# Causal multi-head attention with conditionally executed top-2 mixture-of-experts layers

A Trainium2 kernel in raw Bass, and a series of changes to it. Each change is traced through the code, then its result is given.

Each engine walks one event plan: a prologue, eight batches of four head groups, and an epilogue. TensorE computes row-maximum units (`s`) ahead of the score groups (`st`). The maxima are finished by `mfin`, transposed through `misc` by `mtr`, and written by ScalarE into rows 96 to 107 of `q_stack`, so that the score matmul reads them together with the projected queries. Projections go from ScalarE through `parts` and `part_dram` back into `q_stack` and `k_stack` by DMAs on the sync queue. Semaphores order the engines: `misc_full` and `misc_free` hand over the shared bank, `s_full` and `max_done` the three `s_bank` banks, `st_full` and `exp_done` the score banks, and `part3_ready`, `parts_out` and `stack_in` the projection path; the expert layers run only when a flag computed from the gate counts asks for them.

## The inputs

The reference program's inputs, by name, type and shape:

~~~text
L0_attn_x: float32 [8, 1024, 256]
L0_attn_Wq: float32 [256, 256]
L0_attn_bq: float32 [256]
L0_attn_Wkv: float32 [512, 256]
L0_attn_bkv: float32 [512]
L0_attn_Wo: float32 [256, 256]
L0_attn_bo: float32 [256]
L0_ffn_gate_w: float32 [8, 256]
L0_ffn_w1: float32 [8, 256, 256]
L0_ffn_b1: float32 [8, 256]
L0_ffn_w2: float32 [8, 256, 256]
L0_ffn_b2: float32 [8, 256]
~~~

## The kernel

This version passes the check below. Parts that the changes do not touch are left out, as marked.

~~~python
import concourse.bass as bass
from concourse import mybir
from collections import namedtuple
from contextlib import ExitStack
FP32 = mybir.dt.float32
BF16 = mybir.dt.bfloat16
INT32 = mybir.dt.int32
ALU = mybir.AluOpType
ACT = mybir.ActivationFunctionType
AX = mybir.AxisListType
B, S, D = 8, 1024, 256
H, HD = 16, 16
HG, NG = 4, 4
P = 128
TB = S // P
NT = B * TB
DC = D // P
CW = 512
CT = CW // P
NCH = B * S // CW
TOP2_EARLY = (B - 1) * TB - CT
LOADS = 4
E = 8
CAP = int(1.25 * B * S / E)
EPS = 1e-5
KROWS = 6 * HD
MPARTS = 3
MROWS = MPARTS * HG
VW = HD + 1
BIG = 3.0e38
NU = 48
TOP2_OPS = 12
NGRP = NU // HG
RUNS = ((0, 3, 0), (3, 2, 1), (5, 1, 2))
STACK_DMAS = len(RUNS) + sum(times for _, times, _ in RUNS)
PLACE = {
    "v": (5, 9, 18, 21), "otr3": (1, 12), "qk3": (15, 24), "x_norm": (8, 24), "xt": (27, 30, 38, 44),
    "bo": (8, 20, 28, 36), "ont": (1, 10, 20, 30), "wo": (7, 16, 25, 36), "otr0": (13, 33), "qk0": (4, 23),
    "otr1": (0, 9), "qk1": (5, 26), "gate0": (4, 19, 23, 31, 36),
    "otr2": (1, 9), "qk2": (5, 22), "gate1": (4, 18, 26, 31, 37),
    "end": (24, 26, 29, 32, 35), "top2": 17, "before": ((12, 17), (12, 28)), "xload": 0, "top0": (2, 4), "count0": 2,
    "total0": 7, "pro_qk": (4, 14, 26, 35, 44, 53), "pro_before": (6, 16),
    "mtr": ((33, 40), (39, 42), (14, 40), (14, 42)),
}
NORM_STEP = 1
NORM_LAG = 9
Q2_LAG, Q3_LAG = 3, 5
MFIN_PARTS = (4, 5)
OEV_AT = 0
EARLY = 15
def group_shape(g):
    if g < CT:
        return 0, g, g * P, True
    jb = g - CT
    return 1, jb, max(0, jb - CT) * P, jb >= CT
def score_banks():
    place, n = {}, 0
# ... lines 58 to 64 left out
SCORE_BANKS, NSB = score_banks()
def exps_through(g):
    return SCORE_BANKS[g, HG - 1][0] + 1
def exps_before(i):
    return i - 2 if i >= 3 else max(j for j in range(NSB) if j % 3 == i) + 1 - NSB
def max_units():
    full = [(ib, h, 0, CW, False) for ib in range(CT, TB) for h in range(HG)]
    diag = [(ib, h, ib // CT * CW, (ib % CT + 1) * P, True) for ib in range(TB) for h in range(HG)]
    out = diag[:len(full)]
    for f, d in zip(full, diag[len(full):]):
        out += [f, d]
    return out
MAX_UNITS = max_units()
HALF_UNITS = (CT * HG, NU)
PIECES = {what: ((0, True, (0, 1)),) for what in ("v", "qk", "wo")}
LAST_QUARTERS = range(2, 4)
WARM = (26, 20, 1)
def step_plan(hg, prev, nxt, spec):
    extra, early = {}, {}
    def put(u, *events):
        extra.setdefault(u, []).extend(events)
    def norm_jobs(kind, c, u):
        for t in range(CT):
            put(u + NORM_STEP * t, ("lnstat", kind, c, t))
            put(u + NORM_LAG + NORM_STEP * t, ("lnnorm", kind, c, t))
        put(u + NORM_STEP * CT - NORM_STEP + 1, ("lnaggr", kind, c))
    def project():
        hq = (hg + NG - 1) % NG
        for c, u in enumerate(PLACE[f"qk{hq}"]):
            put(u, ("use", "qk", hq, c))
            put(u + Q2_LAG, ("q2", hq, c))
            put(u + Q3_LAG, ("q3", hq, c))
    def heads_out():
        hq = (hg + NG - 1) % NG
        for c, u in enumerate(PLACE[f"otr{hq}"]):
            put(u, ("use", "otr", hq, c))
    def gate_jobs(c):
        norm, *units = PLACE[f"gate{c}"]
        norm_jobs("last", c, norm)
        for u, job in zip(units, (("xg", c, 0), ("xg", c, 1), ("lg", c), ("lt", c, "last"))):
            put(u, ("use",) + job)
    if hg > 0 or prev:
        heads_out()
    if prev if hg == 0 else nxt:
        project()
    if hg == 0:
        if prev:
            for j, u in enumerate(PLACE["v"]):
                put(u, ("use", "v", j))
        if nxt:
            for c, u in enumerate(PLACE["x_norm"]):
                norm_jobs("next", c, u)
            for i, u in enumerate(PLACE["xt"]):
                put(u, ("use", "xt", i // 2, i % 2))
    if hg == 1:
        for i, u in enumerate(PLACE["bo"]):
            put(u, ("bo", i))
        if prev:
            for j in range(4):
                put(PLACE["ont"][j], ("use", "ont", j))
                put(PLACE["wo"][j], ("use", "wo", j, "last"))
# ... lines 126 to 139 left out
            put(PLACE["total0"], ("use", "total0"))
    if hg == NG - 1 and not nxt:
        for u, job in zip(PLACE["end"], (("otr", 3, 0), ("ont", 0), ("wo", 0, "this"), ("ont", 1),
                                                 ("wo", 1, "this"))):
            put(u, ("use",) + job)
        put(PLACE["end"][-1] + 2, ("outs", 0))
        norm_jobs("this", 0, NU - 1 - NORM_LAG - NORM_STEP * (CT - 1))
        put(PLACE["top2"], ("top2",))
    mid = {}
    for u, events in list(extra.items()):
        for e in events:
            if e[0] == "use" and e[1] in PIECES:
                for back, half, quarters in PIECES[e[1]]:
                    place = mid if half else early
                    place.setdefault(u - back, []).append(("piece", quarters) + e[1:])
    if hg < NG - 1 or nxt:
        for c in range(2):
            for k in range(MFIN_PARTS[c]):
                put(HALF_UNITS[c] - EARLY + k, ("mfin", c, k))
            put(PLACE["mtr"][hg][c], ("use", "mtr", c))
    plan = []
    for g in range(NGRP):
        for h in range(HG):
            plan.append(("st", g, h))
            if h == 0 and not (hg == 0 and not prev and g < 2):
                plan.append(("pv", (g - 2) % NGRP))
            if h == OEV_AT and g in (1, CT + 1) and not (hg == 0 and not prev and g == 1):
                plan.append(("oev", int(g == 1)))
            plan += mid.get(HG * g + h, [])
            u = HG * g + h + EARLY
            ahead = 1 + u // NU
            if hg + ahead < NG or nxt:
                plan.append(("s", ahead, u % NU))
            plan += early.get(HG * g + h, []) + extra.get(HG * g + h, [])
    return [(hg,) + e for e in plan]
def batch_plan(prev, nxt, spec):
    return [e for hg in range(NG) for e in step_plan(hg, prev, nxt, spec)]
def prologue_plan(spec):
    def project(hq, c):
        return [(3, "use", "qk", hq, c), (3, "q2", hq, c), (3, "q3", hq, c)]
    def norm(c):
        return ([(3, "lnstat", "next", c, t) for t in range(CT)] + [(3, "lnaggr", "next", c)]
                + [(3, "lnnorm", "next", c, t) for t in range(CT)])
    def turn(c):
        return [(3, "use", "xt", c, j) for j in range(2)]
    def ones(*which):
        return [(3, "ones", i) for i in which]
    plan = [(3, "warm", WARM[0])] + norm(0) + turn(0) + norm(1) + [(3, "weights",)] + ones(0) + project(0, 0) + turn(1)
    plan += ones(*range(1, NG)) + project(0, 1)
    plan += [(3, "use", "v", j) for j in range(4)] + [(3, "warm", WARM[1])]
    jobs = {}
    for i, u in enumerate(PLACE["pro_qk"]):
        parts = [(3, "piece", (k,), "qk", 1 + i // 2, i % 2) for k in range(3)]
        for job, at in zip(parts + project(1 + i // 2, i % 2), (u - 3, u - 2, u - 1, u, u + 6, u + 8)):
            jobs.setdefault(at, []).append(job)
    if spec:
        for c, u in enumerate(PLACE["pro_before"]):
            jobs.setdefault(u, []).append((3, "use", "lg0", c))
            jobs.setdefault(u + 2, []).append((3, "use", "lt0", c))
    for u in range(NU + EARLY):
        for c in range(2):
            if u == HALF_UNITS[c]:
                plan += [(3, "mfin", c, k) for k in range(MFIN_PARTS[c])]
            if u == HALF_UNITS[c] + 6:
                plan.append((3, "use", "mtr", c))
        plan.append((3, "s", 1 + u // NU, u % NU))
        now = jobs.get(u, [])
        plan += now if any(job[1] in ("use", "piece") for job in now) else now + [(3, "warm", WARM[2])]
    return plan
def epilogue_plan():
    def use(*a):
        return (0, "use") + a
    def side(*a):
        return (0, "side") + a
    def late(*a):
        return (0, "late") + a
    def pair_stats(j):
        return [(0, "lnstat", "pair", 1, t) for t in (2 * j, 2 * j + 1)] + [(0, "lnaggr", "pair", j)]
    def pair_norm(j):
        return [(0, "lnnorm", "pair", 1, t) for t in (2 * j, 2 * j + 1)]
# ... lines 220 to 224 left out
WALK_SEMS = ("misc_full", "misc_free", "stats_ready", "rstd_ready", "rstd_sum", "xn_ready", "rest_ready",
# ... lines 226 to 229 left out
BATCH = {"last": -1, "pair": -1, "this": 0, "next": 1}
def count(plan, kind):
    return sum(e[1] == kind for e in plan)
def make_sections(spec):
# ... lines 234 to 242 left out
PLANS = [make_sections(spec) for spec in (False, True)]
def walk(sig, handle):
    for plan, times, b0, start in PLANS[sig.spec][0]:
        for i in range(times):
            seen = {k: start[k] + i * count(plan, k) for k in start}
            for hg, kind, *a in plan:
                def n(k, more=0):
                    return seen[k] + more
                handle(sig, b0 + i, n, hg, kind, *a)
                if kind in seen:
                    seen[kind] += 1
def wait(eng, sem, value):
    if not isinstance(value, int) or value > 0:
        eng.wait_ge(sem, value)
def program(nc, x, wqk_t, wv_t, wo_t, bqk, bv, bo, gate_t, w1_t, b1, w2_t, b2, out):
    with ExitStack() as ctx:
        ctx.enter_context(nc.allow_non_contiguous_dma(reason="biases and gate columns"))
        def sb(name, shape, dt=FP32):
            return ctx.enter_context(nc.sbuf_tensor(name, shape, dt))
        def pb(name):
            return ctx.enter_context(nc.psum_tensor(name, [P, CW], FP32))
        def sem(name):
            return ctx.enter_context(nc.semaphore(name))
# ... lines 266 to 307 left out
        def gate_tables(wide, narrow):
            return ([w[:, 0:NT * E].rearrange("p (t e) -> p t e", e=E) for w in wide]
                    + [narrow[:, i * NT:(i + 1) * NT].rearrange("p (t e) -> p t e", e=1) for i in range(2)])
# ... lines 311 to 317 left out
        hidden = moe_space[:, 2048:3072].rearrange("p (c t) -> p c t", c=DC)
        hidden_e = moe_space[:, 3072:4096].rearrange("p (c t) -> p c t", c=DC)
        y_e = moe_space[:, 4096:5120].rearrange("p (t f) -> p t f", t=CT)
        st_bank = [pb(f"st{i}") for i in range(3)]
        s_bank = [pb(f"s{i}") for i in range(3)]
        o_bank = pb("o_bank")
        misc = pb("misc")
        side_bank = s_bank[0]
        late_bank = s_bank[1:]
        o_t_late = moe_space[:, 5120:5632].rearrange("p (c t) -> p c t", c=DC)
        prologue_ring = (misc, *st_bank)
        def use_bank(b, n):
            return misc if b >= 0 else prologue_ring[n("use") % len(prologue_ring)]
        misc16 = misc[:, :].bitcast(BF16)
        part_dram = nc.dram_tensor("part_dram", [NG, 2, 3, HG * HD, S], BF16, kind="Internal").ap()
        weights_in = sem("weights_in")
        gate_weight_in = sem("gate_weight_in")
        bias_scaled = sem("bias_scaled")
        consts_ready = sem("consts_ready")
        consts_step = sem("consts_step")
        x_in = [sem(f"x_in{i}") for i in range(LOADS)]
        max_rows_ready = sem("max_rows_ready")
        first, again = (Walk(spec, [sem(f"parts_out{i}_{run}") for i in range(2)],
                             [sem(f"stack_in{i}_{run}") for i in range(NG)],
                             *(sem(f"{name}_{run}") for name in WALK_SEMS))
                        for run, spec in (("first", True), ("again", False)))
        engine_idle = sem("engine_idle")
        x_again = sem("x_again")
        out_again = sem("out_again")
        counted = sem("counted")
        totalled = sem("totalled")
        total_taken = sem("total_taken")
        flag_ready = sem("flag_ready")
        baton = [sem(f"baton{i}") for i in range(2)]
        moe_weights_in = [sem(f"moe_weights_in{i}") for i in range(2)]
        wait_passed = {name: sem(f"wait_passed_{name}") for name in ("sync", "gpsimd")}
        WEIGHT_DMAS = 6
        CONSTS = 2
        STACK_IN = 16 * STACK_DMAS
        GATE_TURNS, CHUNK_TURNS, EXPERT_TURNS = 3, 5, 5
        TURNS = CHUNK_TURNS + E * EXPERT_TURNS
        def lin(b, k, c):
            return b * k + c
        def passed(eng, name):
            eng.sem_inc(wait_passed[name], 1)
        def x_tiles(t0, n):
            return x_all[:, bass.ds(t0, n), :]
        def row_out(t, width):
            return misc[:, t * width:(t + 1) * width]
        def vector_stats(t, tile):
            nc.vector.bn_stats(stats[:, t, :], x_tiles(tile, 1)[:, 0, :])
        def vector_aggregate(eng, tiles=range(CT)):
            eng.drain()
            for t in tiles:
                last = nc.vector.bn_aggr(mean_var[:, t, :], stats[:, t, :])
            return last
        def vector_normalise(t, tile, dst=xn):
            return nc.vector.tensor_scalar(dst[:, t, :], x_tiles(tile, 1)[:, 0, :], mean_var[:, t, 0:1],
                                           rstd[:, t:t + 1], ALU.subtract, ALU.mult)
        def pool_rstd(eng, fenced, value, t0=0, t1=CT):
            nc.gpsimd.tensor_scalar_add(rstd[:, t0:t1], mean_var[:, t0:t1, 1], EPS).then_inc(fenced, 1)
            eng.wait_ge(fenced, value)
            return nc.gpsimd.tensor_tensor(rstd[:, t0:t1], rstd[:, t0:t1], neg_half[:, t0:t1], ALU.pow)
        moe_rstd_sum = [sem(f"moe_rstd_sum{i}") for i in range(2)]
        def tensor_gate_logits(bank, xt):
            for dc in range(DC):
                for t in range(CT):
                    last = nc.tensor.matmul(bank[32 * t:32 * t + 32, 0:P], w_gate[:, dc, :],
                                            xt[:, dc, t * P:(t + 1) * P], start=dc == 0, stop=dc == DC - 1)
            return last
        def tensor_transpose_tiles(dst, src, t0):
            for dc in range(DC):
                for t in range(2):
# ... lines 391 to 394 left out
        def pair_view(bank):
            return bank[:, :].rearrange("p (c t) -> p c t", c=DC)
        def logits_view(bank):
            return bank[:, 0:P].rearrange("p (t e) -> p t e", t=CT)[:, :, 0:E]
        def moe_value(c, e, turn):
            if e is None:
                return c * TURNS + (GATE_TURNS + turn)
            return c * TURNS + (e * EXPERT_TURNS + (GATE_TURNS + CHUNK_TURNS + turn))
        def if_flag(eng, i, value, body):
            eng.wait_ge(flag_ready, value)
            with eng.If(eng.value_load(flag[0:1, i:i + 1], min_val=0, max_val=1) > 0):
                body()
            with eng.Else():
                eng.nop()
        def moe_experts(eng, layer, gate, chunk, expert):
# ... lines 410 to 416 left out
            eng.wait_ge(baton[layer], GATE_TURNS + NCH * TURNS)
        def run(eng, attention, moe, idle, ready, between=lambda: None):
            attention(first)
            idle()
            def redo():
                ready()
                moe(0)
                attention(again)
            def general():
                if_flag(eng, 0, 2, redo)
                between()
                if_flag(eng, 1, 3, lambda: moe(1))
            if_flag(eng, 2, 2, general)
        block = ctx.enter_context(nc.Block())
        @block.sync
        def _(eng):
            def load_x(chunk, landed):
                eng.dma_start(x_tiles(chunk * CT, CT), x[chunk * CT:(chunk + 1) * CT, :, :].rearrange("t p d -> p t d"))\
                   .then_inc(landed, 16)
            for k in range(LOADS):
                load_x(k, x_in[k])
            def moe_sync(layer):
                def expert(c, e):
                    eng.wait_ge(baton[layer], moe_value(c, e, 0))
                    passed(eng, "sync")
                    for dst, src in ((w1_e, w1_t[bass.ds(e, 1), :, :].rearrange("e (c p) f -> p (e c) f", p=P)),
                                     (w2_e, w2_t[bass.ds(e, 1), :, :].rearrange("e (c p) f -> p (e c) f", p=P)),
                                     (b1_e, b1[bass.ds(e, 1), :].rearrange("e (c p) -> p (e c)", p=P)),
                                     (b2_e, b2[bass.ds(e, 1), :].partition_broadcast(P))):
                        eng.dma_start(dst, src).then_inc(moe_weights_in[layer], 16)
                moe_experts(eng, layer, None, None, expert)
            def handle(sig, b, n, hg, kind, *a):
                if kind == "q3":
                    hq, c = a
                    m = (4, hq if hg == 0 else hq + NG)
                    eng.wait_ge(sig.part3_ready, lin(b, 2 * m[0], 2 * m[1] + c + 1))
                    if c == 0:
                        wait(eng, sig.stack_in[hq], lin(b, STACK_IN, 0 if hg == 0 else STACK_IN))
                    for qk in range(2):
                        eng.dma_start(part_dram[hq, qk, :, :, c * CW:(c + 1) * CW].rearrange("k p c -> p k c"),
                                      parts[qk * HG * HD:(qk + 1) * HG * HD, c, :, :]).then_inc(sig.parts_out[c], 16)
                    if b < 0 and hq == 0:
                        eng.wait_ge(sig.parts_out[c], 32)
                        landed, cols = (sig.first_half_in, sig.stack_in[0])[c], slice(c * CW, (c + 1) * CW)
                        for r, times, part in RUNS:
                            rows = slice(r * HD, (r + times) * HD)
                            eng.dma_start(q_stack[rows, hq, :, cols],
                                          part_dram[hq, 0, 0:times, :, cols].rearrange("k (d h) c -> (k d) h c", h=HG))\
                               .then_inc(landed, 16)
                            for copy in range(times):
                                rows = slice((r + copy) * HD, (r + copy + 1) * HD)
                                eng.dma_start(k_stack[rows, hq, :, cols],
                                              part_dram[hq, 1, part, :, cols].rearrange("(d h) c -> d h c", h=HG))\
                                   .then_inc(landed, 16)
                    elif c == 1:
                        for half in range(2):
                            eng.wait_ge(sig.parts_out[half], lin(b, 32 * m[0], 32 * m[1] + 32))
                        wait(eng, sig.pv_done, lin(b, NGRP * m[0], NGRP * (m[1] - 3)))
                        for r, times, part in RUNS:
                            rows = slice(r * HD, (r + times) * HD)
                            eng.dma_start(q_stack[rows, hq, :, :].rearrange("r h c -> r (h c)"),
                                          part_dram[hq, 0, 0:times, :, :].rearrange("k (d h) c -> (k d) (h c)", h=HG))\
                               .then_inc(sig.stack_in[hq], 16)
                            for copy in range(times):
                                rows = slice((r + copy) * HD, (r + copy + 1) * HD)
                                eng.dma_start(k_stack[rows, hq, :, :].rearrange("r h c -> r (h c)"),
                                              part_dram[hq, 1, part, :, :].rearrange("(d h) c -> d (h c)", h=HG))\
                                   .then_inc(sig.stack_in[hq], 16)
                elif kind == "xload":
                    if b + 2 < B:
# ... lines 487 to 489 left out
                elif kind == "outs":
# ... lines 491 to 493 left out
                    else:
                        eng.wait_ge(sig.misc_free, n("use", 1))
                    eng.dma_start(out[(B - 1) * TB + t0:(B - 1) * TB + t0 + tiles, :, :].rearrange("t p d -> p t d"),
                                  x_tiles((B - 1) * TB + t0, tiles)).then_inc(sig.out_written, 16)
                elif kind == "out":
                    eng.wait_ge(sig.misc_free, n("use", 1))
                    eng.dma_start(out[bass.ds(b * TB - TB, TB), :, :].rearrange("t p d -> p t d"),
                                  x_tiles(b * TB - TB, TB)).then_inc(sig.out_written, 16)
            def attention(sig):
                walk(sig, handle)
                eng.wait_ge(sig.out_written, 16 * (B + 2))
            def ready():
                eng.wait_ge(engine_idle, 3)
                for chunk in range(NCH):
                    load_x(chunk, x_again)
            def moe(layer):
                moe_sync(layer)
                if layer == 1:
                    eng.dma_start(out.rearrange("t p d -> p t d"), x_all[:, :, :]).then_inc(out_again, 16)
                    eng.wait_ge(out_again, 16)
# ... lines 514 to 538 left out
            def moe_pool(layer):
                def chunk(c, turn):
                    eng.wait_ge(baton[layer], turn(1))
                    passed(eng, "gpsimd")
                    pool_rstd(eng, moe_rstd_sum[layer], c + 1).then_inc(baton[layer], 1)
                moe_experts(eng, layer, None, chunk, lambda c, e: eng.nop())
# ... lines 545 to 575 left out
            def attention(sig):
                nc.gpsimd.sem_inc(sig.misc_free, 1)
                walk(sig, handle)
            def idle():
                eng.drain().then_inc(engine_idle, 1)
            run(eng, attention, moe_pool, idle, lambda: None)
        @block.scalar
        def _(eng):
# ... lines 584 to 592 left out
                def gate():
                    eng.wait_ge(baton[layer], 1)
                    _, work, left, _, _ = tables[layer]
                    nc.scalar.activation(work, left, ACT.Exp).then_inc(baton[layer], 1)
                def chunk(c, turn):
                    eng.wait_ge(baton[layer], turn(4))
                    for dc in range(DC):
                        last = nc.scalar.activation(xg_t[:, dc, :], st_bank[dc][:, :], ACT.Copy)
                    last.then_inc(baton[layer], 1)
                def expert(c, e):
                    eng.wait_ge(baton[layer], moe_value(c, e, 1))
                    for fc in range(DC):
                        nc.scalar.activation(hidden[:, fc, :], st_bank[fc][:, :], ACT.Identity,
                                             bias=b1_e[:, fc:fc + 1])
                    eng.drain()
                    nc.scalar.activation(hidden_e, hidden, ACT.Exp, scale=-1.0).then_inc(baton[layer], 1)
                moe_experts(eng, layer, gate, chunk, expert)
            def evict(sig, b, n, hg, what, *a):
# ... lines 611 to 614 left out
                if what == "v":
                    j = a[0]
                    nc.scalar.activation(v_aug[:, 2 * j:2 * j + 2, :, 0:HD],
                                         bank[:, :].rearrange("p (t h d) -> p t h d", t=2, d=HD), ACT.Copy)\
                        .then_inc(sig.misc_free, 1)
                elif what == "qk":
                    hq, c = a
                    m = hq if hg == 0 else hq + NG
                    wait(eng, sig.parts_out[c], lin(b, 32 * NG, 32 * m))
                    wait(eng, sig.part3_ready, lin(b, 2 * NG, 2 * m + c))
                    for dst in (qk32[:, :], parts[:, c, 0, :]):
                        last = nc.scalar.activation(dst, bank[:, :], ACT.Identity, bias=qk_bias[:, hq:hq + 1],
                                                    scale=qk_scale[:, :])
                    last.then_inc(sig.misc_free, 1)
                elif what == "xt":
                    c, j = a
                    t0 = c * CW + 2 * j * P
                    nc.scalar.activation(x_t[:, :, t0:t0 + 2 * P], pair_view(bank), ACT.Copy).then_inc(sig.misc_free, 1)
                elif what == "xg":
                    j = a[1]
                    nc.scalar.activation(xg_t[:, :, 2 * j * P:2 * (j + 1) * P], pair_view(bank), ACT.Copy)\
                        .then_inc(sig.misc_free, 1)
                elif what in ("lg", "lg0"):
                    nc.scalar.activation(lg_t[:, :], bank[:, 0:P], ACT.Copy).then_inc(sig.misc_free, 1)
                elif what == "lt":
                    nc.scalar.activation(logits[1][:, bass.ds(b * TB + (a[0] * CT + BATCH[a[1]] * TB), CT), :],
                                         logits_view(bank), ACT.Copy).then_inc(sig.misc_free, 1)
                elif what == "lt0":
                    nc.scalar.activation(logits[0][:, bass.ds(b * TB + (a[0] * CT + TB), CT), :], logits_view(bank),
                                         ACT.Copy).then_inc(sig.misc_free, 1)
                elif what == "ont":
                    for dc in range(DC):
                        last = nc.scalar.activation(o_t[:, dc, :], bank[:, dc * 2 * P:(dc + 1) * 2 * P],
                                                    ACT.Identity, bias=v_bias[:, dc:dc + 1])
                    last.then_inc(sig.misc_free, 1)
                elif what == "mtr":
                    c, hm = a[0], (hg + 1) % NG
                    rows = slice(KROWS, KROWS + MROWS)
                    nc.scalar.activation(q_stack[rows, hm, :, c * CW:(c + 1) * CW],
                                         bank[rows, :].rearrange("p (o c) -> p o c", o=1)
                                         .to_broadcast([MROWS, HG, CW]), ACT.Copy)\
                        .then_inc(sig.misc_free, 1)
            def handle(sig, b, n, hg, kind, *a):
                if kind == "st":
# ... lines 659 to 668 left out
                elif kind == "oev":
                    c = a[0]
                    eng.wait_ge(sig.pv_done, lin(b, NGRP * NG, NGRP * hg + (CT, 0)[c]))
                    nc.scalar.activation(o_raw[:, c * CW:(c + 1) * CW], o_bank[:, :], ACT.Copy).then_inc(sig.o_out, 1)
                elif kind == "use":
                    evict(sig, b, n, hg, *a)
# ... lines 675 to 679 left out
                                                     ACT.Copy)
                    elif what == "lg":
                        taken = nc.scalar.activation(lg_t[:, :], side_bank[:, 0:P], ACT.Copy)
                    else:
                        taken = nc.scalar.activation(logits[1][:, (B - 1) * TB:(B - 1) * TB + CT, :], logits_view(side_bank),
                                                     ACT.Copy)
                    taken.then_inc(sig.side_free, 1)
                elif kind == "late" and a[1] == "ont":
                    eng.wait_ge(sig.late_full, 1)
                    for dc in range(DC):
                        last = nc.scalar.activation(o_t_late[:, dc, :], late_bank[0][:, dc * 2 * P:(dc + 1) * 2 * P],
                                                    ACT.Identity, bias=v_bias[:, dc:dc + 1])
                    last.then_inc(sig.late_free, 1)
                elif kind == "weights":
                    eng.wait_ge(bias_scaled, 1)
            def idle():
                eng.drain().then_inc(engine_idle, 1)
            run(eng, lambda sig: walk(sig, handle), moe_scalar, idle, lambda: None)
        @block.vector
        def _(eng):
            for bank in st_bank + s_bank + [o_bank, misc]:
                nc.vector.memset(bank[:, :], 0.0)
            eng.drain().then_inc(consts_ready, 1)
            def top2_op(given, table, t0, t1, k):
                vec = nc.vector
                chosen, work, left, top, best = (part[:, t0:t1, :] for part in table)
                wide = lambda ap: ap.to_broadcast([P, t1 - t0, E])
                given = given[:, t0:t1, :]
                of, to = ((given, chosen), (left, work))[k // 6]
                eng.drain()
                if k % 6 == 0:
                    vec.tensor_reduce(top[:, :, 0], of, AX.X, ALU.max)
                elif k % 6 == 1:
                    vec.tensor_tensor(work, of, wide(top), ALU.is_equal)
                elif k % 6 == 2:
                    vec.tensor_tensor(work, work, wide(rank[:, :, :]), ALU.mult)
                elif k % 6 == 3:
                    vec.tensor_reduce(best[:, :, 0], work, AX.X, ALU.max)
                elif k % 6 == 4:
                    vec.tensor_tensor(to, work, wide(best), ALU.is_equal)
                elif k == 5:
                    vec.scalar_tensor_tensor(out=left, in0=chosen, scalar=-BIG, in1=given, op0=ALU.mult, op1=ALU.add)
                else:
                    vec.tensor_tensor(chosen, chosen, work, ALU.add)
            def top2(layer, t0, t1):
                for k in range(TOP2_OPS):
                    top2_op(logits[layer], tables[layer], t0, t1, k)
            def count_chosen(chosen):
                eng.drain()
                nc.vector.tensor_reduce(counts[:, :], chosen.rearrange("p t e -> p e t"), AX.X, ALU.add)\
                    .then_inc(counted, 1)
            def keep(layer, taken):
                nc.vector.tensor_scalar(kept[:, layer, :], misc[:, 0:E], float(CAP), None, ALU.is_le).then_inc(taken, 1)
            def decide(i, layers):
                eng.drain()
                nc.vector.tensor_reduce(any_kept[:, :], kept[:, layers, :].rearrange("p l e -> p (l e)"), AX.X, ALU.max)
                eng.drain()
                nc.vector.tensor_copy(flag[:, i:i + 1], any_kept[:, :]).then_inc(flag_ready, 1)
            def moe_vector(layer):
                vec = nc.vector
                chosen, work, left, top, best = tables[layer]
                wide = lambda ap: ap.to_broadcast([P, NT, E])
                def gate():
# ... lines 743 to 756 left out
                    eng.drain()
                    vec.tensor_scalar(work, work, 0.5, None, ALU.mult).then_inc(baton[layer], 1)
                def chunk(c, turn):
                    eng.wait_ge(baton[layer], turn(0))
# ... lines 761 to 768 left out
                def expert(c, e):
                    eng.wait_ge(baton[layer], moe_value(c, e, 2))
                    vec.tensor_scalar(hidden_e, hidden_e, 1.0, None, ALU.add)
                    eng.drain()
                    vec.reciprocal(hidden_e, hidden_e)
                    eng.drain()
                    vec.tensor_tensor(hidden, hidden, hidden_e, ALU.mult).then_inc(baton[layer], 1)
                    eng.wait_ge(baton[layer], moe_value(c, e, 4))
                    for j in range(2):
                        vec.tensor_tensor(y_e[:, 2 * j:2 * j + 2, :],
                                          s_bank[j][:, :].rearrange("p (t d) -> p t d", t=2),
                                          b2_e.to_broadcast([P, 2, D]), ALU.add)
                    eng.drain()
                    for t in range(CT):
                        tile = x_tiles(c * CT + t, 1)[:, 0, :]
                        last = vec.scalar_tensor_tensor(out=tile, in0=y_e[:, t, :],
                                                        scalar=weight[:, bass.ds(c * (CT * E) + e + t * E, 1)],
                                                        in1=tile, op0=ALU.mult, op1=ALU.add)
                    last.then_inc(baton[layer], 1)
# ... lines 788 to 903 left out
            def idle():
                eng.drain().then_inc(engine_idle, 1)
            def ready():
                eng.wait_ge(engine_idle, 3)
                top2(0, 0, NT)
                eng.drain()
                eng.wait_ge(x_again, 16 * NCH)
# ... lines 911 to 925 left out
        def _(eng):
# ... lines 927 to 935 left out
                def expert(c, e):
                    eng.wait_ge(baton[layer], moe_value(c, e, 0))
                    eng.wait_ge(moe_weights_in[layer], c * (64 * E) + e * 64 + 64)
                    for fc in range(DC):
                        for dc in range(DC):
                            last = nc.tensor.matmul(st_bank[fc][:, :], w1_e[:, dc, fc * P:(fc + 1) * P],
                                                    xg_t[:, dc, :], start=dc == 0, stop=dc == DC - 1)
                    last.then_inc(baton[layer], 1)
                    eng.wait_ge(baton[layer], moe_value(c, e, 3))
                    for t in range(CT):
                        for fc in range(DC):
                            last = nc.tensor.matmul(s_bank[t // 2][:, t % 2 * D:(t % 2 + 1) * D],
                                                    hidden[:, fc, t * P:(t + 1) * P], w2_e[:, fc, :],
                                                    start=fc == 0, stop=fc == DC - 1)
                    last.then_inc(baton[layer], 1)
                moe_experts(eng, layer, None, chunk, expert)
            def total_counts():
                return nc.tensor.matmul(misc[:, 0:E], v_aug[:, 0, 0, HD:VW].to_broadcast([P, P]), counts[:, :],
                                        start=True, stop=True)
            def value_out(bank, heads, quarters=range(4)):
                for t, dc in (divmod(k, DC) for k in quarters):
                    last = nc.tensor.matmul(bank[:, t * D:(t + 1) * D], heads[:, dc, t * P:(t + 1) * P],
                                            w_o[:, dc, :], start=dc == 0, stop=dc == DC - 1)
                return last
            def value_rows(bank, j, quarters):
                for t, dc in (divmod(k, DC) for k in quarters):
                    t0 = (2 * j + t) * P
                    last = nc.tensor.matmul(bank[:, t * D:(t + 1) * D], x_t[:, dc, t0:t0 + P],
                                            w_v[:, dc, :], start=dc == 0, stop=dc == DC - 1)
                return last
            def project(bank, hq, c, quarters):
                for half, dc in (divmod(k, DC) for k in quarters):
                    cols = slice(half * CW // 2, (half + 1) * CW // 2)
                    last = nc.tensor.matmul(bank[:, cols], w_qk[:, dc, hq, :], x_t[:, dc, c * CW:(c + 1) * CW][:, cols],
                                            start=dc == 0, stop=dc == DC - 1)
                return last
            def quarter(bank, what, a, quarters):
                if what == "v":
                    return value_rows(bank, a[0], quarters)
                if what == "qk":
                    return project(bank, *a, quarters)
                return value_out(bank, o_t, quarters)
            v_taken, xt_taken = {}, {}
            def bank_taken(sig, b, n, what, a):
                if b >= 0 or what == "lt0":
                    eng.wait_ge(sig.misc_free, n("use", 1))
                else:
                    wait(eng, sig.misc_free, n("use", 1) + 1 - len(prologue_ring))
                    if what in ("qk", "v", "lg0"):
                        eng.wait_ge(sig.misc_free, xt_taken[a[0] // 2 if what == "v" else a[-1]])
            def fill(sig, b, n, hg, what, *a):
                bank = use_bank(b, n)
# ... lines 988 to 1024 left out
                    for t in range(CT):
                        last = nc.tensor.matmul(bank[KROWS:KROWS + MROWS, t * P:(t + 1) * P],
                                                max_parts[:, :, :, :].rearrange("p k h t -> p (k h) t")[:, :, c * CT + t],
                                                ident16[:, :], start=True, stop=True)
                last.then_inc(sig.misc_full, 1)
            def handle(sig, b, n, hg, kind, *a):
                if kind == "st":
                    g, h = a
                    qc, jb, off, _ = group_shape(g)
                    u = HG * g + h
                    if u == 0:
                        if b == 0 and hg == 0:
                            eng.wait_ge(max_rows_ready, MPARTS + 1)
                            eng.wait_ge(sig.misc_free, n("use", 1))
                        eng.wait_ge(sig.stack_in[hg], lin(b, STACK_IN, STACK_IN))
                    i, part, share, width = SCORE_BANKS[g, h]
                    if part == 0:
                        wait(eng, sig.exp_done, lin(b, NSB * NG, NSB * hg + exps_before(i)))
                    score = nc.tensor.matmul(st_bank[i % 3][:, part * width:(part + 1) * width],
                                     k_stack[0:KROWS + MROWS, hg, h, jb * P:(jb + 1) * P],
                                     q_stack[0:KROWS + MROWS, hg, h, qc * CW + off:(qc + 1) * CW],
                                     start=True, stop=True)
                    if part == share - 1:
                        score.then_inc(sig.st_full, 1)
                elif kind == "s":
                    ahead, u = a
                    hm = (hg + ahead) % NG
                    ib, h, j0, width, _ = MAX_UNITS[u]
                    if u == 0 and b < 0 and ahead == 1:
                        eng.wait_ge(sig.first_half_in, STACK_IN)
                    elif u == (HALF_UNITS[0] if b < 0 and ahead == 1 else 0):
                        eng.wait_ge(sig.stack_in[hm], lin(b, STACK_IN, STACK_IN * (1 + (hg + ahead) // NG)))
                    wait(eng, sig.max_done, lin(b, NU * NG, NU * (hg + ahead) + u - 2))
                    nc.tensor.matmul(s_bank[u % 3][:, 0:width], q_stack[0:KROWS, hm, h, ib * P:(ib + 1) * P],
                                     k_stack[0:KROWS, hm, h, j0:j0 + width], start=True, stop=True)\
                        .then_inc(sig.s_full, 1)
                elif kind == "pv":
# ... lines 1062 to 1069 left out
                    if hg == 0 and not back and jb % 2 == 0 and diag:
                        eng.wait_ge(sig.misc_free, v_taken[jb // 2])
                    if diag:
                        eng.wait_ge(sig.sel_done, lin(b, 8 * NG, 8 * of + (g if g < CT else g - CT) + 1))
                    else:
                        eng.wait_ge(sig.exp_done, lin(b, NSB * NG, NSB * of + exps_through(g)))
                    for h in range(HG):
                        last = nc.tensor.matmul(o_bank[32 * h:32 * h + VW, off:CW],
# ... lines 1078 to 1110 left out
                elif kind == "weights":
                    eng.wait_ge(weights_in, 16 * WEIGHT_DMAS)
                    eng.wait_ge(gate_weight_in, 16)
            def attention(sig):
                walk(sig, handle)
                eng.wait_ge(counted, 2 if sig.spec else 3)
                total_counts().then_inc(totalled, 1)
            run(eng, attention, moe_tensor, lambda: None, lambda: None)
_OUT_SHAPE = (NT, P, D)
def kernel(L0_attn_x, L0_attn_Wq, L0_attn_bq, L0_attn_Wkv, L0_attn_bkv, L0_attn_Wo, L0_attn_bo,
# ... lines 1121 to 1124 left out
    def grouped(q, k):
        parts = [p.reshape(p.shape[:-1] + (NG, HG, HD)).swapaxes(-1, -2).reshape(p.shape[:-1] + (NG, HG * HD))
                 for p in (q, k)]
        return np.concatenate(parts, axis=-1)
# ... lines 1129 to 1147 left out
    args = [nc.dram_tensor(n, v.shape, mybir.dt.from_np(v.dtype), kind="ExternalInput").ap()
            for n, v in arrays.items()]
    out = nc.dram_tensor("out", _OUT_SHAPE, FP32, kind="ExternalOutput").ap()
# ... lines 1151 to 1154 left out
~~~

## The check

Each version is built for the chip and then run in the instruction-level simulator with its race detector on. The run must end, and the outputs must be finite and agree with the reference within bounds. A version can fail by a data race (a PSUM bank conflict among them), a semaphore race, a deadlock, NaN or inf, wrong values, a read of memory that it has not written, or a refusal by the build. The simulator fills memory that was never written with NaN and refuses most reads of bytes that still belong to an earlier tile.

## Change 1, to the kernel above

~~~diff
--- before.py
+++ after.py
@@ -39,7 +39,7 @@
     "otr1": (0, 9), "qk1": (5, 26), "gate0": (4, 19, 23, 31, 36),
     "otr2": (1, 9), "qk2": (5, 22), "gate1": (4, 18, 26, 31, 37),
     "end": (24, 26, 29, 32, 35), "top2": 17, "before": ((12, 17), (12, 28)), "xload": 0, "top0": (2, 4), "count0": 2,
-    "total0": 7, "pro_qk": (4, 14, 26, 35, 44, 53), "pro_before": (6, 16),
+    "total0": 7, "pro_qk": (4, 14), "pro_before": (6, 17),
     "mtr": ((33, 40), (39, 42), (14, 40), (14, 42)),
 }
 NORM_STEP = 1
@@ -79,7 +79,31 @@
 PIECES = {what: ((0, True, (0, 1)),) for what in ("v", "qk", "wo")}
 LAST_QUARTERS = range(2, 4)
 WARM = (26, 20, 1)
+FRONT = 24
+FRONT_RAMP = ((0, FRONT), (12, NU), (NU, 2 * NU + 2), (2 * NU, 3 * NU + 6), (3 * NU, 4 * NU + 10), (4 * NU, 5 * NU + EARLY))
+FRONT_QK = ((2, 5), (2, 17), (3, 27), (3, 37))
+FRONT_MTR = {(0, 1): 12, (1, 0): 31, (1, 1): NU + 3, (2, 0): NU + 20, (2, 1): NU + 46, (3, 0): 2 * NU + 16,
+             (3, 1): 2 * NU + 45, (4, 0): 3 * NU + 14, (4, 1): 3 * NU + 43}
+def maxima_by(t):
+    for (t0, n0), (t1, n1) in zip(FRONT_RAMP, FRONT_RAMP[1:]):
+        if t <= t1:
+            return n0 + (n1 - n0) * (t - t0) // (t1 - t0)
+def front_maxima():
+    units, more = {}, {}
+    for t in range(NG * NU):
+        for i in range(maxima_by(t), maxima_by(t + 1)):
+            group, u = divmod(i, NU)
+            units.setdefault(t, []).append((group - t // NU, u))
+            for c in range(2):
+                for k in range(MFIN_PARTS[c]):
+                    first = i + 1 - HALF_UNITS[c]
+                    if first % NU == 0 and 0 <= first // NU <= NG and i >= FRONT:
+                        more.setdefault(t, []).append(("of", first // NU - 1, "mfin", c, k))
+    for (group, c), t in FRONT_MTR.items():
+        more.setdefault(t, []).append(("of", group - 1, "use", "mtr", c))
+    return units, more
 def step_plan(hg, prev, nxt, spec):
+    front_units, front_more = front_maxima() if not prev else (None, {})
     extra, early = {}, {}
     def put(u, *events):
         extra.setdefault(u, []).extend(events)
@@ -107,6 +131,11 @@
         heads_out()
     if prev if hg == 0 else nxt:
         project()
+    if hg == 0 and not prev:
+        for i, (hq, u) in enumerate(FRONT_QK):
+            put(u, ("use", "qk", hq, i % 2))
+            put(u + Q2_LAG, ("q2", hq, i % 2))
+            put(u + Q3_LAG, ("q3", hq, i % 2))
     if hg == 0:
         if prev:
             for j, u in enumerate(PLACE["v"]):
@@ -152,7 +181,10 @@
                 for back, half, quarters in PIECES[e[1]]:
                     place = mid if half else early
                     place.setdefault(u - back, []).append(("piece", quarters) + e[1:])
-    if hg < NG - 1 or nxt:
+    if not prev:
+        for u in range(NU):
+            put(u, *front_more.get(NU * hg + u, ()))
+    elif hg < NG - 1 or nxt:
         for c in range(2):
             for k in range(MFIN_PARTS[c]):
                 put(HALF_UNITS[c] - EARLY + k, ("mfin", c, k))
@@ -168,10 +200,12 @@
             plan += mid.get(HG * g + h, [])
             u = HG * g + h + EARLY
             ahead = 1 + u // NU
-            if hg + ahead < NG or nxt:
+            if not prev:
+                plan += [("s",) + unit for unit in front_units.get(NU * hg + HG * g + h, ())]
+            elif hg + ahead < NG or nxt:
                 plan.append(("s", ahead, u % NU))
             plan += early.get(HG * g + h, []) + extra.get(HG * g + h, [])
-    return [(hg,) + e for e in plan]
+    return [e[1:] if e[0] == "of" else (hg,) + e for e in plan]
 def batch_plan(prev, nxt, spec):
     return [e for hg in range(NG) for e in step_plan(hg, prev, nxt, spec)]
 def prologue_plan(spec):
@@ -196,7 +230,7 @@
         for c, u in enumerate(PLACE["pro_before"]):
             jobs.setdefault(u, []).append((3, "use", "lg0", c))
             jobs.setdefault(u + 2, []).append((3, "use", "lt0", c))
-    for u in range(NU + EARLY):
+    for u in range(FRONT):
         for c in range(2):
             if u == HALF_UNITS[c]:
                 plan += [(3, "mfin", c, k) for k in range(MFIN_PARTS[c])]
@@ -1037,6 +1071,8 @@
                             eng.wait_ge(max_rows_ready, MPARTS + 1)
                             eng.wait_ge(sig.misc_free, n("use", 1))
                         eng.wait_ge(sig.stack_in[hg], lin(b, STACK_IN, STACK_IN))
+                    if b == 0 and hg == 0 and (g, h) == (CT, 0):
+                        eng.wait_ge(sig.misc_free, n("use", 1))
                     i, part, share, width = SCORE_BANKS[g, h]
                     if part == 0:
                         wait(eng, sig.exp_done, lin(b, NSB * NG, NSB * hg + exps_before(i)))
~~~

The change cuts the prologue to `FRONT` maxima units and two projected head groups, moving the remaining maxima, projections, `mfin` and `mtr` into the first batch. Two things are to be checked: whether each relocated `mtr` follows its `mfin` parts and precedes the `st` matmuls reading those `q_stack` rows, and whether `part3_ready`, `stack_in` and `max_done` thresholds match the new event order.

`front_maxima` emits a half's `mfin` parts at its last unit: units 47, 63, 95, 111, 143, 159, 191, 207 and 239 fall at t = 11, 23, 46, 60, 90, 105, 134, 149 and 178. `FRONT_MTR` has 12, 31, 51, 68, 94, 112, 141, 158 and 187, each later. Group 0, `c == 0` stays in the prologue, at 16 and 22 of 24. The `misc_free` wait added at `(CT, 0)`, t = 16, covers the `mtr` at 12. Each other `mtr` is followed by a further `use` before its `st` reads (37, 52, 71, 96, 122, 145, 166, 193), where `bank_taken` requires all earlier evictions.

The prologue's `q3` events ask `part3_ready` for 1 to 4. With `hg == 0`, `m[1]` is `hq`, so `FRONT_QK` asks for 5 to 8, and step 1 goes on with 9. Its `q3` events at 22 and 42 raise `stack_in[2]` and `stack_in[3]` to 144, which units 96 (t = 47) and 144 (t = 91) await. Unit i waits for `max_done` at i - 2. Units run unbroken from 24 to 254, and the next batch opens with 255.

Verdict: it passes the check.

Result: the version passed the check.

## Change 2, on top of change 1

~~~diff
--- before.py
+++ after.py
@@ -1071,8 +1071,6 @@
                             eng.wait_ge(max_rows_ready, MPARTS + 1)
                             eng.wait_ge(sig.misc_free, n("use", 1))
                         eng.wait_ge(sig.stack_in[hg], lin(b, STACK_IN, STACK_IN))
-                    if b == 0 and hg == 0 and (g, h) == (CT, 0):
-                        eng.wait_ge(sig.misc_free, n("use", 1))
                     i, part, share, width = SCORE_BANKS[g, h]
                     if part == 0:
                         wait(eng, sig.exp_done, lin(b, NSB * NG, NSB * hg + exps_before(i)))
~~~

The change removes the TensorE wait on `misc_free` before the first batch's score matmul at `(CT, 0)`. Two things are to be checked: whether the `misc_free` wait at `u == 0` covers the `q_stack` maxima rows read by groups below `CT`, and whether the remaining `exp_done` and `misc_free` waits order ScalarE's `mtr` write for `c == 1` before group `CT` reads it.

GpSimd sets `misc_free` to 1 and every eviction adds one, so the wait for `n("use", 1)` at `u == 0` passes only when all prologue uses are evicted. The prologue's `mtr` for `c == 0` at u = 22 is among them. Groups 0 to 3 read `qc == 0`, columns 0 to 511, which that eviction wrote; the first place holds.

The `mtr` for `c == 1` stands at t = 12, that is `(3, 0)`, and group `CT` starts at t = 16 reading `qc == 1`. If its bank is i, `exps_before(i)` is i - 2, which covers exps through bank i - 3. `part` and `share` pack heads of one group: group 3's four 128-column scores fill bank i - 1, and group 2's 256-column scores fill i - 2 and i - 3. Bank i - 3 thus belongs to units 8 and 9, whose exp precedes the `mtr` on ScalarE's FIFO queue.

`FRONT_QK` brings the next `misc_free` wait that counts this `mtr` only at 17. The `s` matmuls wait for `stack_in` and `max_done`, which say nothing of ScalarE's `mtr` write. TensorE can therefore read rows 96 to 107 of `q_stack`, columns from 512, before any write to them.

Verdict: it reads memory that it has not written, or goes out of bounds.

Result: the version read memory that it had not written, or went out of bounds.

~~~text
RuntimeError: Attempt to read data for sbuf tensor q_stack (id: 27) accessed memory that's partially uninitialized
~~~

## Change 3, on top of change 1

~~~diff
--- before.py
+++ after.py
@@ -96,8 +96,8 @@
             units.setdefault(t, []).append((group - t // NU, u))
             for c in range(2):
                 for k in range(MFIN_PARTS[c]):
-                    first = i + 1 - HALF_UNITS[c]
-                    if first % NU == 0 and 0 <= first // NU <= NG and i >= FRONT:
+                    first = i - HALF_UNITS[c] - k
+                    if first % NU == 0 and 0 <= first // NU <= NG and (first or c):
                         more.setdefault(t, []).append(("of", first // NU - 1, "mfin", c, k))
     for (group, c), t in FRONT_MTR.items():
         more.setdefault(t, []).append(("of", group - 1, "use", "mtr", c))
@@ -1071,8 +1071,6 @@
                             eng.wait_ge(max_rows_ready, MPARTS + 1)
                             eng.wait_ge(sig.misc_free, n("use", 1))
                         eng.wait_ge(sig.stack_in[hg], lin(b, STACK_IN, STACK_IN))
-                    if b == 0 and hg == 0 and (g, h) == (CT, 0):
-                        eng.wait_ge(sig.misc_free, n("use", 1))
                     i, part, share, width = SCORE_BANKS[g, h]
                     if part == 0:
                         wait(eng, sig.exp_done, lin(b, NSB * NG, NSB * hg + exps_before(i)))
~~~

The change emits each first-batch `mfin` part after a successive maxima unit and removes the `misc_free` wait before the score matmul at `(CT, 0)`. Two things are to be checked: whether all `mfin` parts for group 0, `c == 1` can finish before the `mtr` that `FRONT_MTR` places at 12, and whether group `CT` reads `q_stack` only after that `mtr` is evicted.

The new condition puts part k of a half's `mfin` at unit `HALF_UNITS[c] + k`, counted from its group's first. For group 0, `c == 1` these are units 48 to 52. `maxima_by` places unit 48 at t = 12, 49 at 13, 50 and 51 at 14, and 52 at 15. `FRONT_MTR` still has `(0, 1): 12`, appended after part 0. The `mtr` therefore stands in the walk before parts 1 to 4, although its matmuls read the finished `max_parts` of that half and so need them.

TensorE has issued units 0 to 48 when it reaches the `mtr`, so `s_full` is 49. The maxima come out of PSUM, which GpSimd cannot read, and VectorE takes them in walk order. Its next one, unit 49, needs `s_full` at 50, and part 1 lies behind it. The matmul of unit 49 is at t = 13, behind TensorE's held `mtr`. Neither engine can move: a deadlock.

The second place holds another fault: without the `misc_free` wait, group `CT` is no longer held for the eviction. That score matmul is at t = 16, which TensorE never reaches.

Verdict: it deadlocks.

Result: the version deadlocked.

~~~text
DeadlockException: Deadlock detected!
simulate(): machine quiescent with 34 timeline(s) still parked — deadlock:
  core 0 I-103: parked on SemWait { wait: SyncWait { sync_type: semaphore, id: 124, ant_name: Some("part3_ready_first"), wait_mode: sem_ge_imm, wait_value: Some(6), wait_reg: None }, receive_overhead_ns: 0 }
  core 0 I-11535: parked on SemWait { wait: SyncWait { sync_type: semaphore, id: 130, ant_name: Some("s_full_first"), wait_mode: sem_ge_imm, wait_value: Some(50), wait_reg: None }, receive_overhead_ns: 7 }
  core 0 I-11536: parked on DeviceAcquire { device: Engine { engine: DVE, component: WAIT_STAGE }, role: OTHER, parts: DeviceParts { mask: 65535, mode: 0 } }
[cut]
~~~
